# A change to a kernel

A Trainium2 kernel in raw Bass. Each change is traced through the code before it is run; then its result is given, and at the end why.

## The inputs

The reference program's inputs, by name, type and shape:

~~~text
dense_ctx: float32 [1024, 16]
ids: int32 [1024, 50]
tbl_0: float32 [1250, 300]
tbl_1: float32 [1250, 300]
tbl_2: float32 [1250, 300]
tbl_3: float32 [1000, 300]
tbl_4: float32 [1250, 300]
tbl_5: float32 [1250, 300]
tbl_6: float32 [1000, 300]
tbl_7: float32 [12500, 300]
tbl_8: float32 [1000, 300]
tbl_9: float32 [12500, 300]
tbl_10: float32 [1250, 300]
tbl_11: float32 [1000, 300]
tbl_12: float32 [1250, 300]
tbl_13: float32 [1000, 300]
tbl_14: float32 [1250, 300]
tbl_15: float32 [1250, 300]
tbl_16: float32 [1250, 300]
tbl_17: float32 [1000, 300]
tbl_18: float32 [12500, 300]
tbl_19: float32 [12500, 300]
tbl_20: float32 [1250, 300]
tbl_21: float32 [12500, 300]
tbl_22: float32 [1250, 300]
tbl_23: float32 [1250, 300]
tbl_24: float32 [1250, 300]
tbl_25: float32 [12500, 300]
tbl_26: float32 [1250, 300]
tbl_27: float32 [1000, 300]
tbl_28: float32 [1250, 300]
tbl_29: float32 [1250, 300]
tbl_30: float32 [1000, 300]
tbl_31: float32 [1250, 300]
tbl_32: float32 [1000, 300]
tbl_33: float32 [1000, 300]
tbl_34: float32 [1000, 300]
tbl_35: float32 [1000, 300]
tbl_36: float32 [1250, 300]
tbl_37: float32 [1250, 300]
tbl_38: float32 [1250, 300]
tbl_39: float32 [1000, 300]
tbl_40: float32 [1000, 300]
tbl_41: float32 [1000, 300]
tbl_42: float32 [1000, 300]
tbl_43: float32 [1000, 300]
tbl_44: float32 [1000, 300]
tbl_45: float32 [1000, 300]
tbl_46: float32 [1000, 300]
tbl_47: float32 [1000, 300]
tbl_48: float32 [1000, 300]
tbl_49: float32 [1000, 300]
r_label_embedding: float32 [1024, 200, 300]
W_top1: float32 [216, 512]
b_top1: float32 [512]
W_top2: float32 [512, 256]
b_top2: float32 [256]
W_top3: float32 [256, 1]
L0_rec_w1: float32 [300, 8]
L0_rec_b1: float32 [8]
L0_rec_w2: float32 [8, 1]
L0_rec_w3: float32 [300, 8]
L0_rec_b3: float32 [8]
L0_rec_w4: float32 [8, 1]
L0_rec_w5: float32 [600, 300]
L0_rec_b5: float32 [300]
L0_rec_w6: float32 [300, 300]
L0_rec_b6: float32 [300]
L0_rec_w7: float32 [44850, 300]
L0_rec_b7: float32 [300]
L0_rec_w8: float32 [600, 300]
L0_rec_b8: float32 [300]
L0_rec_v: float32 [300, 4]
~~~

## The kernel

This version passes the check below. Parts that the changes do not touch are left out, as marked.

~~~python
import concourse.bass as bass
import numpy as np
from concourse import mybir
BATCH, FEATS, EMB, KEYS = 1024, 50, 300, 200
DENSE, HID1, HID2, RANK, ATT = 16, 512, 256, 4, 8
VOCAB = [1250, 1250, 1250, 1000, 1250, 1250, 1000, 12500, 1000, 12500, 1250, 1000, 1250, 1000, 1250,
         1250, 1250, 1000, 12500, 12500, 1250, 12500, 1250, 1250, 1250, 12500, 1250, 1000, 1250, 1250,
         1000, 1250, 1000, 1000, 1000, 1000, 1250, 1250, 1250, 1000] + [1000] * 10
ROWS = sum(VOCAB)
PAD = float(np.float32(-2 ** 32 + 1))
LEAST = float(np.finfo(np.float32).min)
P = 128
BT = BATCH // P
CH = EMB // 3
HALF = P // 2
XT = FEATS // 2
XW = EMB + 1
PARTS, PSAM = 4, 16
ROUNDS = 6
BLOCK = [0, 5, 9, 13, 17, 21, 25]
NXB = len(BLOCK) - 1
GROUPS, BLK, SUB = 5, 30, 15
WIN = 2 * BLK
LEFT = 11
TILES_C = WIN + LEFT
KT = GROUPS * TILES_C
NPAIR = (KT + 1) // 2
H2W = EMB + 100
NEARBY = 8
ORDER = []
for n_ in range(WIN):
    ORDER.append(("window", n_))
    if n_ % 5 == 4 and n_ // 5 < LEFT:
        ORDER.append(("left", n_ // 5))
JOIN = [0, 125, 224, 316, 390, 511, 601, 685]
END = [j + KT for j in JOIN]
NSTEP = max(END)
FROM = 331
NF, NH = 6, 7
AHEAD = {1: 16, 2: 10, 3: 6, 4: 6}
AHEAD_IN = 5
LEFT_AHEAD = 5
LA = max(AHEAD.values())
NS = 4
WS, HS = 5, 3
GAP = 9
ZK = 5
ZT = KEYS // ZK
ZR = 5
Z_RATE = {4: 2.8, 3: 1.6, 2: 2.4, 1: 1.7, 0: 5.0}
TAIL, TOP = 5, 4
JOINS = [4] + [2] * (BT - 1)
LAST_IN = [j - 1 for j in JOINS]
H_UNITS = 3
FIRST_JOINS, WINS_IN = 2, 3
ATT_STEPS = 13
SWAPS = 3
STAGES, WEIGHED, POOL_FROM = 4, 4, 8
ROWS_FIRST = 22
BESIDE = {2: 32, 3: 37, 4: 31, 5: 30, 6: 22, 7: 18, 8: 20, 9: 24, 10: 19, 11: 17,
          12: 18, 13: 14, 14: 16, 15: 17, 16: 12, 17: 14}
BEGIN = {n_: sum(BESIDE[a] for a in range(2, n_)) for n_ in range(2, 19)}
ACC, ABANK, OUT8, POOLED, MISC = 0, 4, 6, 6, 7
FOLD = 0
def row_of(s, t, e):
    return 64 * t + 32 * s + e
def feature(c, s, t, e):
    return 150 * s + BLK * c + SUB * t + e
def split_index(n):
    s, r = divmod(n, BLK)
    return s, r // SUB, r % SUB
def left_pairs():
    out = [(BLK * s + a, BLK * s + b) for s in range(2) for a in range(BLK) for b in range(a + 1, BLK)]
    out += [(a, BLK + b) for a in range(NEARBY, BLK) for b in range(NEARBY, BLK)]
    return out
def pair_indices():
# ... lines 77 to 80 left out
    for c in range(GROUPS):
        for a, (kind, n) in enumerate(ORDER):
            k = TILES_C * c + a
            if kind == "window":
# ... lines 85 to 87 left out
                ok[k] = True
                if s == 1 and SUB * t + e < NEARBY:
                    ok[k, 4 * BLK:] = False
            else:
                for p, (x, y) in enumerate(pairs[P * n:P * (n + 1)]):
                    i[k, p], j[k, p], ok[k, p] = feature(c, *split_index(x)), feature(c, *split_index(y)), True
    return i, j, ok
def selectors():
    one = np.zeros((P, WIN), np.float32)
    for n in range(WIN):
        r = row_of(*split_index(n))
        one[[r, r + SUB], n] = 1
    both = np.zeros((P, LEFT, 2, P), np.float32)
    for n, (x, y) in enumerate(left_pairs()):
        for a, f in enumerate((x, y)):
            r = row_of(*split_index(f))
            both[[r, r + SUB], n // P, a, n % P] = 1
    return np.concatenate([one, both.reshape(P, -1), np.eye(P, dtype=np.float32)], axis=1)
def active(s):
    return sorted((t for t in range(BT) if JOIN[t] <= s < END[t]), key=lambda t: SLOT[t])
def slots():
    out = {}
    for t in range(BT):
        held = {out[a]: END[a] for a in range(t)}
        free = [b for b in range(NS) if held.get(b, -GAP) + GAP <= JOIN[t]]
        out[t] = min(free, key=lambda b: (held.get(b, -1), b))
    return out
SLOT = slots()
BEFORE = {t: max([a for a in range(t) if SLOT[a] == SLOT[t]], default=None) for t in range(BT)}
OUT_BANK = [OUT8 if t in BEFORE.values() else ACC + SLOT[t] for t in range(BT)]
def runs(s):
    out, n = [], 0
    at = [SLOT[t] for t in active(s)]
    while n < len(at):
        m = n + 1
        while m < len(at) and (m == n + 1 or at[m] - at[m - 1] == at[n + 1] - at[n]):
            m += 1
        step = at[n + 1] - at[n] if m - n > 1 else 1
        out.append((n, slice(at[n], at[m - 1] + 1, step), m - n))
        n = m
    return out
def tile_of(s):
    c, a = divmod(s % KT, TILES_C)
    return c, ORDER[a][0], ORDER[a][1]
def left_count(s):
    full, a = divmod(s, TILES_C)
    return full * LEFT + sum(kind == "left" for kind, _ in ORDER[:a])
def left_step(n):
    full, m = divmod(n, LEFT)
    return full * TILES_C + ORDER.index(("left", m))
FULL_AT, FULL_FREE = [], []
at_, holder_ = 0, [None] * (NF * NS)
for s_ in range(NSTEP):
# ... lines 141 to 146 left out
BUNCH, BUNCH_OF = [], []
for s_ in range(NSTEP):
# ... lines 149 to 152 left out
ISSUE, MADE_AT = [], {}
# ... lines 154 to 159 left out
PAIR_BEGIN = [s for s in range(NSTEP) if s % KT % 2 == 0]
PAIR_END = [min(b + 1, b // KT * KT + KT - 1) for b in PAIR_BEGIN]
SPLIT_PAIRS = [q for q, b in enumerate(PAIR_BEGIN)
               if b >= FROM and len(active(b)) == len(active(PAIR_END[q])) >= NS - 1]
SPLIT_STEP = [False] * NSTEP
for q_ in SPLIT_PAIRS:
    SPLIT_STEP[PAIR_BEGIN[q_]:PAIR_END[q_] + 1] = [True] * (PAIR_END[q_] + 1 - PAIR_BEGIN[q_])
SPLIT_SUM = [sum(SPLIT_STEP[:s_ + 1]) for s_ in range(NSTEP)]
def is_split(s):
    return SPLIT_STEP[s]
def split_steps(s):
    return SPLIT_SUM[s]
def pair_at(s):
    return PAIR_BEGIN.index(s if s in PAIR_BEGIN else s - 1)
def on_pool(r):
    return r % (3 if len(active(PAIR_BEGIN[SPLIT_PAIRS[r]])) == NS else 2) != 0
def low_counts(r):
    n = sum(on_pool(a) for a in range(r + 1))
    return n, r + 1 - n
def plan():
    taken, at = set(), {}
    lefts = {ISSUE[p] - LEFT_AHEAD for p in range(NSTEP) if tile_of(p)[1] == "left"}
    def place(key, s):
        while s in taken or s in lefts:
            s += 1
        taken.add(s)
        at[key] = s
        return s
# ... lines 188 to 203 left out
        assert s + WINS_IN <= ISSUE[JOIN[t]], (t, s, JOIN[t])
    for u in range(FIRST_JOINS, JOINS[0]):
        place(("join", 0, u), 3 * (u - FIRST_JOINS) + 2 - LA)
    for u in range(TAIL - H_UNITS):
        place(("tail", 0, H_UNITS + u), 3 * u)
    dots, fin = {}, {}
    s, t, done, credit = 0, 0, 0, 0.0
    zend = {}
    while t < BT:
        a = len(fin)
        if a < BT and s >= END[a] + 1 and (a == 0 or s > fin[a - 1]) and (
                a == 0 or OUT_BANK[a] != OUT8 or s > zend.get(a - 1, s)):
            fin[a] = place(("fin", a, 0), s) + 2
        if t in fin and s > fin[t]:
            credit = min(credit + Z_RATE[len(active(s + AHEAD[4]))], 8.0)
            n = min(int(credit), KEYS - done)
            credit -= n
            if n:
                dots[s] = (t, done, done + n)
            done += n
            if done == KEYS:
                zend[t] = s
                b = max(s, NSTEP + 3) + 1
                for u in range(TOP):
                    b = place(("top", t, u), b) + 1
                t, done = t + 1, 0
        s += 1
    loops = max([s, *at.values()]) + 1
    return at, split_at, fin, dots, zend, loops
UNIT_AT, HSPLIT_AT, FIN_AT, DOTS, ZEND, LOOPS = plan()
UNITS_OF = {}
for key_, s_ in UNIT_AT.items():
    UNITS_OF.setdefault(s_, []).append(key_)
LEFT_AT = {}
for p_ in range(NSTEP):
    if tile_of(p_)[1] == "left":
        in_ = max([UNIT_AT["join", t_, LAST_IN[t_]] + 1 for t_ in active(p_) if t_ > 0], default=-LA)
        LEFT_AT.setdefault(min(max(ISSUE[p_] - LEFT_AHEAD, in_, -LA), ISSUE[p_]), []).append(p_)
UNIT = {}
for key_ in [("tail", 0, u_) for u_ in range(H_UNITS)] + [("join", 0, u_) for u_ in range(FIRST_JOINS)]:
    UNIT[key_] = len(UNIT)
for s_ in range(-LA, LOOPS):
    for p_ in LEFT_AT.get(s_, ()):
        UNIT["left", p_, 0] = len(UNIT)
    for key_ in UNITS_OF.get(s_, ()):
        UNIT[key_] = len(UNIT)
def window_of(s):
    c, kind, m = tile_of(s)
    return c + GROUPS * split_index(m)[0] if kind == "window" else -1
FIRST_USE = {next(s for s in range(KT) if window_of(s) >= 4 * u_ - GROUPS): u_ for u_ in range(FIRST_JOINS, JOINS[0])}
assert all(UNIT_AT["join", 0, u_] < ISSUE[s_] for s_, u_ in FIRST_USE.items())
CHUNK_AT = {}
for s_, (t_, a_, b_) in DOTS.items():
    for k_ in range(a_, b_):
        if k_ % ZK == ZK - 1:
            CHUNK_AT[t_ * ZT + k_ // ZK] = s_
def beside(s):
    for n in range(2, 18):
        if BEGIN[n] <= s < BEGIN[n] + BESIDE[n]:
            return n, s - BEGIN[n], BESIDE[n]
    return None
def share(total, parts, n):
    return range(total * n // parts, total * (n + 1) // parts)
def block_of(t):
    return max(t - 1, 0) // PARTS
def build(nc, t_table, t_ids, t_offs, t_le, t_w7, t_vi, t_vj, t_att, t_w5, t_w6, t_w8,
          t_wt1, t_bt1, t_wt2, t_bt2, t_wt3, t_dense, t_ident, t_sel, t_mask, t_pick, out):
    f32, f32r, i32 = mybir.dt.float32, mybir.dt.float32r, mybir.dt.int32
    ALU, ACT, AX = mybir.AluOpType, mybir.ActivationFunctionType, mybir.AxisListType
    from contextlib import ExitStack
    ctx = ExitStack()
    with ctx:
        top = 16512
        def sb(name, shape, dt=f32, at=None):
            nonlocal top
            size = 4 * int(np.prod(shape[1:]))
            size = -(-size // 32) * 32
            if at is None:
                at = top
                top += size
            ends[name] = at + size
            return nc.alloc_sbuf_tensor_at(name, shape, dt, offset=at)
        ends = {}
        def sem(name):
            return ctx.enter_context(nc.semaphore(name))
# ... lines 289 to 296 left out
        out8 = sb("out8", [P, BT, EMB])
# ... lines 298 to 318 left out
        le = sb("le", [P, ZR, ZK, EMB], at=ends["w7L"])
# ... lines 320 to 329 left out
        zc = sb("zc", [P, BT, KEYS + DENSE], at=small)
# ... lines 331 to 359 left out
        ps = ctx.enter_context(nc.psum_tensor("ps", [P, 8, 512], f32))
# ... lines 361 to 369 left out
        le_in = [sem(f"le_in{g}") for g in range(ZR)]
# ... lines 371 to 389 left out
        rsum_done = sem("rsum_done")
        q_done = sem("q_done")
        hs_high = sem("hs_high")
        hs_low = sem("hs_low")
        spread_i = sem("spread_i")
        product = sem("product")
        high = sem("high")
        low = sem("low")
        high_w7 = sem("high_w7")
        low_w7_pool = sem("low_w7_pool")
        low_w7_dve = sem("low_w7_dve")
        summed = sem("summed")
        f7_out = sem("f7_out")
        out8_mm = sem("out8_mm")
        zdone = sem("zdone")
        unit_mm = sem("unit_mm")
        unit_ev = sem("unit_ev")
        def cols(n, m):
            return slice(n * P, (n + m) * P)
        def shared(p, n, m):
            at = (p - BUNCH[BUNCH_OF[p]][0]) * len(active(p)) + n
            return slice(at * P, (at + m) * P)
        def ring(p, n, m):
            return slice((FULL_AT[p] + n) * P, (FULL_AT[p] + n + m) * P)
        rows_out = nc.dram_tensor("rows_out", (BT, EMB + P, P), f32).ap()
        block = ctx.enter_context(nc.Block())
        @block.sync
        def _(sp):
            for dst, src in ((ids[:, :], t_ids), (offs[:, :], t_offs), (w2rep[:, :, :], t_att[:, :, 0:P]),
                             (w1row[:, :, :], t_att[:, :, P:P + XW]), (sel[:, :], t_sel), (mask[:, :, :], t_mask),
                             (ident[:, :], t_ident)):
                sp.dma_start(dst, src).then_inc(att_in, 16)
            sp.dma_start(stage[:, :], t_pick).then_inc(stage_in, 16)
            sp.wait_ge(x_in[0][0], 16 * BLOCK[1])
            sp.dma_start(vi, t_vi).then_inc(v_in, 16)
            sp.dma_start(vj, t_vj).then_inc(v_in, 16)
            sp.wait_ge(x_in[0][NXB - 1], 16 * PARTS)
            for dst, src, done in ((w6T, t_w6, fold_in), (w8, t_w8, fold_in), (w5, t_w5, const_in)):
                sp.dma_start(dst[0:CH, :, :], src[0:CH, :, :]).then_inc(done, 16)
                sp.dma_start(dst[CH:CH + 1, :, :], src[CH:CH + 1, :, :]).then_inc(done, 16)
            for dst, src in ((bt1[:, :], t_bt1), (bt2[:, :], t_bt2), (wt3[:, :], t_wt3)):
                sp.dma_start(dst, src).then_inc(const_in, 16)
            def load_w7(n):
                if n >= WS:
                    if n - WS in SPLIT_PAIRS:
                        r = SPLIT_PAIRS.index(n - WS)
                        if on_pool(r):
                            sp.wait_ge(low_w7_pool, low_counts(r)[0])
                        else:
                            sp.wait_ge(low_w7_dve, low_counts(r)[1])
                    else:
                        sp.wait_ge(summed, PAIR_END[n - WS] + 1)
                kp = PAIR_BEGIN[n] % KT // 2
                sp.dma_start(w7[:, n % WS, :, :].rearrange("p k u -> p (k u)"), t_w7[kp, :, :]
                             ).then_inc(w7_in[n % WS], 16)
            def load_le(c):
                if c >= ZR:
                    sp.wait_ge(zdone, c - ZR + 1)
                else:
                    sp.wait_ge(pooled, 2 * BT * NXB)
                t, a = divmod(c, ZT)
                sp.dma_start(le[:, c % ZR, :, :].rearrange("p k u -> p (k u)"),
                             t_le[t * P:(t + 1) * P, a * ZK * EMB:(a + 1) * ZK * EMB]).then_inc(le_in[c % ZR], 16)
            ahead = 2 * WS - 2
            first_le = max(FROM, UNIT_AT["tail", BT - 1, TAIL - 1]) + 20
            n, c = 0, 0
            for s in range(-LA - ahead, LOOPS):
                while n < len(PAIR_BEGIN) and PAIR_BEGIN[n] <= s + ahead:
                    load_w7(n)
                    n += 1
                if s == first_le:
                    sp.wait_ge(unit_ev, UNIT["tail", BT - 1, TAIL - 1] + 1)
                    sp.dma_start(wt1[:, :, :], t_wt1).then_inc(dense_in, 16)
                    sp.dma_start(wt2[:, :, :], t_wt2).then_inc(dense_in, 16)
                    sp.dma_start(zc[:, :, KEYS:], t_dense.rearrange("(t p) c -> p t c", p=P)).then_inc(dense_in, 16)
                while c < BT * ZT and s >= first_le and (c < ZR or CHUNK_AT[c - ZR] <= s):
                    load_le(c)
                    c += 1
                for t in range(BT):
                    if s == UNIT_AT["top", t, TOP - 1] + 1:
                        sp.wait_ge(unit_ev, UNIT["top", t, TOP - 1] + 1)
                        sp.dma_start(out[:, t * P:(t + 1) * P], yrow[:, t % 2, :]).then_inc(y_out[t % 2], 16)
            for t in range(BT):
                if UNIT_AT["top", t, TOP - 1] + 1 >= LOOPS:
                    sp.wait_ge(unit_ev, UNIT["top", t, TOP - 1] + 1)
                    sp.dma_start(out[:, t * P:(t + 1) * P], yrow[:, t % 2, :]).then_inc(y_out[t % 2], 16)
            for n in range(2):
                sp.wait_ge(y_out[n], BT // 2 * 16)
        @block.gpsimd
        def _(pool):
            nc.gpsimd.memset(padrow[:, :], PAD).then_inc(init_done, 1)
            nc.gpsimd.memset(x[:, :, :, EMB:XW], 1.0).then_inc(init_done, 1)
            nc.gpsimd.memset(hs[:, :, :].bitcast(f32), 0.0).then_inc(init_done, 1)
            nc.gpsimd.memset(lone_at[:, :, :], LEAST).then_inc(init_done, 1)
            nc.gpsimd.memset(neg_at[:, :, :], LEAST).then_inc(init_done, 1)
            pool.wait_ge(att_in, 7 * 16)
            for n in range(2 * BT):
                slot = n % 2
                if n >= 2:
                    pool.wait_ge(pooled, (n - 2) * NXB + 1)
                nc.gpsimd.tensor_tensor(idx[:, slot, :], ids[:, n * XT:(n + 1) * XT], offs[:, :],
                                        ALU.add).then_inc(idx_ready, 1)
                pool.wait_ge(idx_ready, n + 1)
                for b in range(NXB):
                    if n >= 2 and b:
                        pool.wait_ge(pooled, (n - 2) * NXB + b + 1)
                    for t in range(BLOCK[b], BLOCK[b + 1]):
                        nc.gpsimd.indirect_dma_start(
                            out=x[:, slot, t, 0:EMB], out_offset=None, in_=t_table,
                            in_offset=bass.IndirectOffsetOnAxis(ap=idx[:, slot, t:t + 1], axis=0),
                        ).then_inc(x_in[slot][b], 16)
            def low_part(p):
                n = len(active(p)) * P
                pool.wait_ge(high, split_steps(p))
                if split_steps(p) > NH:
                    pool.wait_ge(summed, p - NH + 1)
                nc.gpsimd.tensor_tensor(crossL[:, p % NH, 0:n], full[:, ring(p, 0, len(active(p)))],
                                        crossH[:, p % NH, 0:n].bitcast(f32), ALU.subtract).then_inc(low, 1)
            def low_weights(r):
                m = SPLIT_PAIRS[r]
                pool.wait_ge(high_w7, r + 1)
                nc.gpsimd.tensor_tensor(w7L[:, r % HS, :, :], w7[:, m % WS, :, :],
                                        w7H[:, r % HS, :, :].bitcast(f32), ALU.subtract).then_inc(low_w7_pool, 1)
            for s in range(-LA, NSTEP):
                for r, m in enumerate(SPLIT_PAIRS):
                    if PAIR_BEGIN[m] - 3 == s and on_pool(r):
                        low_weights(r)
                for p in MADE_AT.get(s, ()):
                    if is_split(p):
                        low_part(p)
        @block.vector
        def _(dve):
            def scores(n, ts):
                slot = n % 2
                for t in ts:
                    if t == 0 and n > 0:
                        dve.wait_ge(es_done, n)
                    if t in BLOCK:
                        m = BLOCK.index(t)
                        dve.wait_ge(x_in[slot][m], (n // 2 + 1) * 16 * (BLOCK[m + 1] - BLOCK[m]))
                    if n > 0 or t > 1:
                        dve.wait_ge(score_step, n * XT + (t - 1))
                    for head in range(2):
                        last = nc.vector.scalar_tensor_tensor(
                            junkv[:, 2 * ((t + slot) % 2) + head, :], x[:, slot, t, 0:EMB], 1.0,
                            wv[:, head, 0:EMB], ALU.mult, ALU.mult, accum_out=score[:, head, t:t + 1])
                    last.then_inc(score_step, 1)
            def maxima(n, stage):
                done = n * ATT_STEPS
                rest = es[:, :, 1:XT].rearrange("p h (f j) -> p h j f", j=PARTS)
                if stage == 0:
                    dve.wait_ge(abs_done, (n + 1) * XT)
                    nc.vector.tensor_scalar(iszero[:, :], absum[:, :], 0.0, None, ALU.is_equal).then_inc(att_step, 1)
                    dve.wait_ge(att_step, done + 1)
                    dve.wait_ge(es_done, n + 1)
                    nc.vector.nop(nofuse=True)
                    for head in range(2):
                        last = nc.vector.copy_predicated(es[:, head, :], iszero[:, :], padrow[:, :])
                    last.then_inc(att_step, 1)
                    dve.wait_ge(att_step, done + 2)
                    nc.vector.reduce_max(mx[:, :, :], rest, AX.X).then_inc(att_step, 1)
                elif stage == 1:
                    dve.wait_ge(swap_step, n * SWAPS + 1)
                    nc.vector.tensor_tensor(lone[:, :], lone[:, :], es[:, :, 0], ALU.max).then_inc(att_step, 1)
                    dve.wait_ge(att_step, done + 4)
                    lv = lone[:, :]
                    lv = bass.AP(lv.tensor, lv.offset, [lv.ap[0], [1, 2], [0, PARTS]])
                    nc.vector.copy_predicated(lone_at[:, :, :], mask[:, :, :], lv).then_inc(att_step, 1)
                    dve.wait_ge(att_step, done + 5)
                    nc.vector.tensor_tensor(mx[:, :, :], mx[:, :, :], lone_at[:, :, :], ALU.max).then_inc(att_step, 1)
                elif stage == 2:
                    dve.wait_ge(swap_step, n * SWAPS + 2)
                    nc.vector.tensor_tensor(mx[:, :, :], mx[:, :, :], mxo[:, :, :], ALU.max).then_inc(att_step, 1)
                else:
                    dve.wait_ge(swap_step, n * SWAPS + 3)
                    nc.vector.tensor_tensor(mx[:, :, :], mx[:, :, :], mxo[:, :, :], ALU.max).then_inc(att_step, 1)
                    dve.wait_ge(att_step, done + 8)
                    nc.vector.stream_shuffle(mxo[:, :, :], mx[:, :, :], [a ^ PSAM for a in range(32)]
                                             ).then_inc(att_step, 1)
                    dve.wait_ge(att_step, done + 9)
                    nc.vector.tensor_tensor(mx[:, :, :], mx[:, :, :], mxo[:, :, :], ALU.max).then_inc(att_step, 1)
                    dve.wait_ge(att_step, done + 10)
                    nc.vector.tensor_scalar(negmax[:, :, :], mx[:, :, :], -1.0, None, ALU.mult).then_inc(att_step, 1)
                    dve.wait_ge(att_step, done + 11)
                    nc.vector.copy_predicated(neg_at[:, :, :], mask[:, :, :], negmax[:, :, :]).then_inc(att_step, 1)
                    dve.wait_ge(att_step, done + 12)
                    nc.vector.reduce_max(neg_lone[:, :], neg_at[:, :, :], AX.X).then_inc(att_step, 1)
            def reciprocal(n):
                dve.wait_ge(pooled, (n + 1) * NXB)
                nc.vector.reciprocal(rsum[:, n % 2:n % 2 + 1], ps[:, POOLED, EMB:XW]).then_inc(rsum_done, 1)
            def spread(n):
                dve.wait_ge(ew_done, n + 1)
                if n > 0:
                    dve.wait_ge(pooled, n * NXB)
                e = ew[:, :, 0:1]
                v = sel[:, 0:HALF]
                nc.vector.tensor_tensor(
                    pm[:, 0:P].rearrange("p (j h b) -> p j h b", j=PARTS, h=2),
                    bass.AP(e.tensor, e.offset, [e.ap[0], [0, PARTS], [XT, 2], [0, PSAM]]),
                    bass.AP(v.tensor, v.offset, [v.ap[0], [PSAM, PARTS], [0, 2], [1, PSAM]]),
                    ALU.mult).then_inc(lone_done, 1)
            def spread_rest(n):
                e = ew[:, :, 1:2]
                v = sel[:, HALF:HALF + PSAM]
                nc.vector.tensor_tensor(
                    pm[:, P:].rearrange("p (t h b) -> p t h b", h=2, b=PSAM),
                    bass.AP(e.tensor, e.offset, [e.ap[0], [1, XT - 1], [XT, 2], [0, PSAM]]),
                    bass.AP(v.tensor, v.offset, [v.ap[0], [0, XT - 1], [0, 2], [1, PSAM]]),
                    ALU.mult).then_inc(pm_done, 1)
            def low_half(t):
                dve.wait_ge(hs_high, t + 1)
                hv = h2[:, t, 0:EMB].rearrange("p (s a e) -> p a s e", s=2, e=SUB)
                sv = hs[:, :, :].rearrange("p c (t s e) -> p (c t) s e", t=2, s=2)
                nc.vector.tensor_tensor(sv[:, :, :, SUB:2 * SUB], hv, sv[:, :, :, 0:SUB].bitcast(f32),
                                        ALU.subtract).then_inc(hs_low, 1)
            def products(p):
# ... lines 606 to 619 left out
                if kind == "left":
                    dve.wait_ge(unit_ev, UNIT["left", p, 0] + 1)
                    n = len(active(p))
                    last = nc.vector.scalar_tensor_tensor(
                        full[:, ring(p, 0, n)], ps[:, ABANK + BUNCH_OF[p] % 2, shared(p, 0, n)],
                        gate[:, p % KT:p % KT + 1], bsel[:, left_count(p) % 2, cols(0, n)], ALU.mult, ALU.mult)
                else:
                    g = c + GROUPS * split_index(m)[0]
                    for n, at, w in runs(p):
                        last = nc.vector.scalar_tensor_tensor(
                            full[:, ring(p, n, w)].rearrange("p (t b) -> p t b", b=P),
                            ps[:, ABANK + BUNCH_OF[p] % 2, shared(p, n, w)].rearrange("p (t b) -> p t b", b=P),
                            gate[:, p % KT:p % KT + 1], wins[:, at, g, :], ALU.mult, ALU.mult)
                last.then_inc(product, 1)
            def low_weights(r):
                m = SPLIT_PAIRS[r]
                dve.wait_ge(high_w7, r + 1)
                nc.vector.tensor_tensor(w7L[:, r % HS, :, :], w7[:, m % WS, :, :],
                                        w7H[:, r % HS, :, :].bitcast(f32), ALU.subtract).then_inc(low_w7_dve, 1)
            def key_scores(t, a, b):
                for k in range(a, b):
                    c = t * ZT + k // ZK
                    if k == 0:
                        dve.wait_ge(out8_mm, t + 1)
                        if t == 0:
                            dve.wait_ge(unit_ev, UNIT["tail", BT - 1, TAIL - 1] + 1)
                    if k % ZK == 0:
                        dve.wait_ge(le_in[c % ZR], (c // ZR + 1) * 16)
                    last = nc.vector.scalar_tensor_tensor(
                        le[:, c % ZR, k % ZK, :], le[:, c % ZR, k % ZK, :], 1.0, ps[:, OUT_BANK[t], 0:EMB],
                        ALU.mult, ALU.mult, accum_out=zc[:, t, k:k + 1])
                    if k % ZK == ZK - 1:
                        last.then_inc(zdone, 1)
            nc.vector.memset(qT[96:CH + 1, 0, :, :], 1.0).then_inc(init_done, 1)
            dve.wait_ge(wv_ready, 1)
            dve.wait_ge(init_done, 6)
            scores(0, range(ROWS_FIRST))
            dve.wait_ge(v_in, 32)
            nc.vector.tensor_tensor(vi, vi, vj, ALU.mult).then_inc(g_step, 1)
            dve.wait_ge(g_step, 1)
            nc.vector.reduce_sum(gate[:, :], vi.rearrange("p (t c) -> p t c", c=RANK), AX.X).then_inc(g_step, 1)
# ... lines 661 to 697 left out
        def _(act):
            def absolutes(n, ts):
                slot = n % 2
                for t in ts:
                    if t in BLOCK:
                        m = BLOCK.index(t)
                        act.wait_ge(x_in[slot][m], (n // 2 + 1) * 16 * (BLOCK[m + 1] - BLOCK[m]))
                    if t == 0 and n > 0:
                        act.wait_ge(att_step, (n - 1) * ATT_STEPS + 1)
                    if n > 0 or t > 0:
                        act.wait_ge(abs_done, n * XT + t)
                    nc.scalar.activation(junka[:, :], x[:, slot, t, 0:EMB], ACT.Abs,
                                         accum_out=absum[:, t:t + 1]).then_inc(abs_done, 1)
            def exp_scores(n):
                act.wait_ge(score_step, (n + 1) * XT)
                if n > 0:
                    act.wait_ge(ew_done, n)
                for head in range(2):
                    last = nc.scalar.activation(es[:, head, :], score[:, head, :], ACT.Exp,
                                                bias=wv[:, head, EMB:XW])
                last.then_inc(es_done, 1)
            def swap(n, stage):
                done = n * ATT_STEPS
                if stage == 0:
                    act.wait_ge(att_step, done + 2)
                    nc.scalar.activation(lone[0:HALF, :], es[HALF:P, :, 0], ACT.Copy)
                    last = nc.scalar.activation(lone[HALF:P, :], es[0:HALF, :, 0], ACT.Copy)
                elif stage == 1:
                    act.wait_ge(att_step, done + 6)
                    nc.scalar.activation(mxo[0:HALF, :, :], mx[HALF:P, :, :], ACT.Copy)
                    last = nc.scalar.activation(mxo[HALF:P, :, :], mx[0:HALF, :, :], ACT.Copy)
                else:
                    act.wait_ge(att_step, done + 7)
                    for a in range(4):
                        b = a ^ 1
# ... lines 733 to 735 left out
            def exp_weights(n):
                act.wait_ge(att_step, (n + 1) * ATT_STEPS)
                if n > 0:
                    act.wait_ge(lone_done, n)
                    act.wait_ge(pm_done, n)
                for head in range(2):
                    for j in range(PARTS):
                        nc.scalar.activation(ew[:, head, 1 + j:XT:PARTS], es[:, head, 1 + j:XT:PARTS], ACT.Exp,
                                             bias=negmax[:, head, j:j + 1])
                    last = nc.scalar.activation(ew[:, head, 0:1], es[:, head, 0:1], ACT.Exp,
                                                bias=neg_lone[:, head:head + 1])
                last.then_inc(ew_done, 1)
            def spread(n, samples):
                if samples[0] == 0:
                    act.wait_ge(ew_done, n + 1)
                    if n > 0:
                        act.wait_ge(pooled, n * NXB)
                for b in samples:
                    last = nc.scalar.activation(
                        pm[:, P:].rearrange("p (t h b) -> p t h b", h=2, b=PSAM)[:, :, :, b],
                        ew[:, :, 1:XT].rearrange("p h t -> p t h"), ACT.Copy, scale=sel[:, HALF + b:HALF + b + 1])
                if samples[-1] == PSAM - 1:
                    last.then_inc(pm_done, 1)
            def normalise(n):
                act.wait_ge(rsum_done, n + 1)
                nc.scalar.activation(q[:, n % 2, :], ps[:, POOLED, 0:EMB],
                                     ACT.Copy, scale=rsum[:, n % 2:n % 2 + 1]).then_inc(q_done, 1)
            def tail_unit(t, j):
                blocks = ps[0:CH, MISC, 0:3 * P].rearrange("p (c b) -> p c b", c=3)
# ... lines 765 to 791 left out
            def high_half(t):
                act.wait_ge(unit_ev, UNIT["tail", t, H_UNITS - 1] + 1)
                if t > 0:
                    act.wait_ge(unit_ev, UNIT["join", t - 1, LAST_IN[t - 1]] + 1)
                act.wait_ge(init_done, 6)
                hv = h2[:, t, 0:EMB].rearrange("p (s a e) -> p a s e", s=2, e=SUB)
                sv = hs[:, :, :].rearrange("p c (t s e) -> p (c t) s e", t=2, s=2)
                nc.scalar.activation(sv[:, :, :, 0:SUB], hv, ACT.Copy).then_inc(hs_high, 1)
            def join_unit(t, j):
                act.wait_ge(unit_mm, UNIT["join", t, j] + 1)
# ... lines 802 to 822 left out
            def fin_unit(t):
                act.wait_ge(unit_mm, UNIT["fin", t, 0] + 1)
                if t > 0:
                    act.wait_ge(out8_mm, t)
                nc.scalar.activation(featT, ps[0:CH, MISC, 0:3 * P].rearrange("p (c b) -> p c b", c=3),
                                     ACT.Copy).then_inc(unit_ev, 1)
            def top_unit(t, j):
                act.wait_ge(unit_mm, UNIT["top", t, j] + 1)
                if j == 0:
                    last = nc.scalar.activation(zT[:, :, :], ps[0:108, MISC, 0:2 * P]
                                                .rearrange("p (c b) -> p c b", c=2), ACT.Copy)
                elif j == TOP - 1:
                    if t >= 2:
                        act.wait_ge(y_out[t % 2], t // 2 * 16)
                    last = nc.scalar.activation(yrow[0:1, t % 2, :], ps[0:1, MISC, 0:P], ACT.Copy)
                else:
                    dst, b_, n = ((y1, bt1, HID1 // P), (y2, bt2, HID2 // P))[j - 1]
                    for c in range(n):
                        last = nc.scalar.activation(dst[:, c, :], ps[:, MISC, c * P:(c + 1) * P], ACT.Relu,
                                                    bias=b_[:, c:c + 1])
                last.then_inc(unit_ev, 1)
            def unit(kind, t, j):
                if kind == "tail":
                    tail_unit(t, j)
                elif kind == "join":
                    join_unit(t, j)
                elif kind == "fin":
                    fin_unit(t)
                else:
                    top_unit(t, j)
            def left_rows(p):
                act.wait_ge(unit_mm, UNIT["left", p, 0] + 1)
                m = left_count(p)
                if m >= 2:
                    act.wait_ge(product, left_step(m - 2) + 1)
                n = len(active(p)) * P
                nc.scalar.activation(bsel[:, m % 2, 0:n], ps[:, MISC, 0:n], ACT.Copy).then_inc(unit_ev, 1)
            def high_part(p):
                n = len(active(p)) * P
                act.wait_ge(product, p + 1)
                if split_steps(p) > NH:
                    act.wait_ge(summed, p - NH + 1)
                elif split_steps(p) == 1:
                    act.wait_ge(pooled, 2 * BT * NXB)
                nc.scalar.activation(crossH[:, p % NH, 0:n], full[:, ring(p, 0, len(active(p)))], ACT.Copy).then_inc(high, 1)
            def high_weights(r):
                m = SPLIT_PAIRS[r]
                act.wait_ge(w7_in[m % WS], (m // WS + 1) * 16)
                if r >= HS:
                    act.wait_ge(summed, PAIR_END[SPLIT_PAIRS[r - HS]] + 1)
                elif r == 0:
                    act.wait_ge(pooled, 2 * BT * NXB)
                nc.scalar.activation(w7H[:, r % HS, :, :], w7[:, m % WS, :, :], ACT.Copy).then_inc(high_w7, 1)
            def f7_rows(t):
                act.wait_ge(summed, END[t])
                nc.scalar.activation(h2[:, t, 0:EMB], ps[:, ACC + SLOT[t], 0:EMB], ACT.Copy).then_inc(f7_out, 1)
            act.wait_ge(stage_in, 16)
            nc.scalar.activation(pick[:, :], stage[:, :], ACT.Copy).then_inc(picked, 1)
            act.wait_ge(wv_mm, 1)
            nc.scalar.activation(wv[:, :, :], ps[:, 0:2, 0:XW], ACT.Copy).then_inc(wv_ready, 1)
            act.wait_ge(wv_ready, 1)
            absolutes(0, range(XT))
            exp_scores(0)
            for piece in range(SWAPS):
                swap(0, piece)
            exp_weights(0)
            absolutes(1, range(ROWS_FIRST))
            normalise(0)
            act.wait_ge(fold_mm, 1)
            nc.scalar.activation(w68[:, 0, :], ps[0:CH + 1, FOLD, 0:EMB], ACT.Copy)
            nc.scalar.activation(w68[0:CH, 1:3, :], ps[0:CH, FOLD + 1:FOLD + 3, 0:EMB], ACT.Copy).then_inc(folded, 1)
            absolutes(1, range(ROWS_FIRST, XT))
            exp_scores(1)
# ... lines 896 to 907 left out
            for s in range(-LA, LOOPS):
# ... lines 909 to 916 left out
                if beside(s):
                    n, i, size = beside(s)
                    if 2 <= n - 1 < 2 * BT:
# ... lines 920 to 923 left out
                        if WEIGHED <= i < POOL_FROM:
                            spread(n - 1, share(PSAM, POOL_FROM - WEIGHED, i - WEIGHED))
                    if 2 <= n - 2 < 2 * BT and i == 0:
                        normalise(n - 2)
                    if n < 2 * BT:
                        absolutes(n, share(XT, size, i))
                        if i == size - 1:
                            exp_scores(n)
                for t in range(1, BT):
                    if HSPLIT_AT[t] == s:
                        high_half(t)
                for key in UNITS_OF.get(s, ()):
                    unit(*key)
                for t in range(BT):
                    if END[t] == s:
                        f7_rows(t)
        @block.tensor
        def _(pe):
            pe.wait_ge(att_in, 7 * 16)
            for head in range(2):
                last = nc.tensor.matmul(ps[:, head, 0:XW], w2rep[:, head, :], w1row[:, head, :],
                                        start=True, stop=True)
            last.then_inc(wv_mm, 1)
            def pool_rows(n, rounds):
                parts = pm[:, P:].rearrange("p (t m) -> p t m", m=2 * PSAM)
                for f in rounds:
                    if f == 0:
                        pe.wait_ge(pm_done, n + 1)
                        pe.wait_ge(lone_done, n + 1)
                        if n > 0:
                            pe.wait_ge(q_done, n)
                        nc.tensor.matmul(ps[:, POOLED, 0:XW], pm[:, 0:P], x[:, n % 2, 0, :], start=True, stop=False)
                    for j in range(PARTS):
                        t = PARTS * f + j
                        last = nc.tensor.matmul(ps[32 * j:32 * (j + 1), POOLED, 0:XW], parts[:, t, :],
                                                x[:, n % 2, 1 + t, :], start=False, stop=(f == ROUNDS - 1),
                                                tile_position=(0, 32 * j))
                    last.then_inc(pooled, 1)
            def fold_weights():
                pe.wait_ge(fold_in, 4 * 16)
                for a in range(3):
                    rows = slice(0, CH + 1) if a == 0 else slice(a * CH + 1, (a + 1) * CH + 1)
# ... lines 966 to 974 left out
            def ready(u):
                if u > 0:
                    pe.wait_ge(unit_ev, u)
            def transposes(src):
                for c in range(3):
                    last = nc.tensor.transpose(ps[0:CH, MISC, c * P:(c + 1) * P],
                                               src[:, c * CH:(c + 1) * CH], ident[:, :])
                return last
            def small_products(terms):
                for a, (lhs, rhs) in enumerate(terms):
                    last = nc.tensor.matmul(ps[:, MISC, 0:EMB], lhs, rhs, start=(a == 0), stop=(a == len(terms) - 1))
                return last
            def tail_unit(t, j):
                ready(UNIT["tail", t, j])
                rows = [CH + 1, CH, CH]
                if j == 0:
                    pe.wait_ge(q_done, t * 2 + 2)
                if j < 2:
                    last = transposes(q[:, j, :])
# ... lines 994 to 1002 left out
            def join_unit(t, j):
                ready(UNIT["join", t, j])
                if j == 0:
                    pe.wait_ge(hs_low, t + 1)
                for n in range(4):
                    b = 4 * j + n
                    if b < GROUPS:
                        last = nc.tensor.matmul(ps[:, MISC, n * P:(n + 1) * P], hs[:, b, :], unity, start=True, stop=True)
                    elif t == 0 and b < 3 * GROUPS:
                        w = (BLK * (b - GROUPS) + BLK) % EMB
                        last = nc.tensor.transpose(ps[:, MISC, n * P:(n + 1) * P], h2[:, t, w:w + P], ident[:, :])
                last.then_inc(unit_mm, 1)
            def fin_unit(t):
                ready(UNIT["fin", t, 0])
                pe.wait_ge(f7_out, t + 1)
                transposes(h2[:, t, 0:EMB]).then_inc(unit_mm, 1)
            def finish_out8(t):
                pe.wait_ge(unit_ev, UNIT["fin", t, 0] + 1)
                if t == 0:
                    pe.wait_ge(q_done, 2 * BT)
                if t > 0 and OUT_BANK[t] == OUT8:
                    pe.wait_ge(zdone, t * ZT)
                nc.tensor.matmul(ps[:, OUT_BANK[t], 0:EMB], ident[:, :], out8[:, t, :], start=True, stop=False)
                for c in range(3):
                    last = nc.tensor.matmul(ps[:, OUT_BANK[t], 0:EMB], featT[:, c, :], w8[0:CH, 3 + c, :], start=False,
                                            stop=(c == 2))
                last.then_inc(out8_mm, 1)
            def top_unit(t, j):
                ready(UNIT["top", t, j])
                if j == 0:
                    pe.wait_ge(zdone, (t + 1) * ZT)
                    pe.wait_ge(dense_in, 48)
                    for c in range(2):
                        last = nc.tensor.transpose(ps[0:108, MISC, c * P:(c + 1) * P],
                                                   zc[:, t, c * 108:(c + 1) * 108], ident[:, :])
                elif j == TOP - 1:
                    for k in range(HID2 // P):
                        last = nc.tensor.matmul(ps[0:1, MISC, 0:P], wt3[:, k:k + 1], y2[:, k, :],
                                                start=(k == 0), stop=(k == HID2 // P - 1))
                else:
                    src, w, kn, mn = ((zT, wt1, 2, HID1 // P), (y1, wt2, HID1 // P, HID2 // P))[j - 1]
                    for m in range(mn):
                        for k in range(kn):
                            last = nc.tensor.matmul(ps[:, MISC, m * P:(m + 1) * P], w[:, k, m * P:(m + 1) * P],
                                                    src[:, k, :], start=(k == 0), stop=(k == kn - 1))
                last.then_inc(unit_mm, 1)
            def unit(kind, t, j):
                if kind == "tail":
                    tail_unit(t, j)
                elif kind == "join":
                    join_unit(t, j)
                elif kind == "fin":
                    fin_unit(t)
                else:
                    top_unit(t, j)
            def left_features(p):
                c, kind, m = tile_of(p)
                ready(UNIT["left", p, 0])
                lhs = pick[:, WIN + (2 * m + 1) * P:WIN + (2 * m + 2) * P]
                for n, at, w in runs(p):
                    last = nc.tensor.matmul(ps[:, MISC, cols(n, w)].rearrange("p (t b) -> p t b", b=P),
                                            lhs, hT2[:, at, c, :], start=True, stop=True)
                last.then_inc(unit_mm, 1)
            def features(p):
                c, kind, m = tile_of(p)
                for t in range(BT):
                    if JOIN[t] == p:
                        pe.wait_ge(unit_ev, UNIT["join", t, 1] + 1)
                if kind == "left":
                    lhs = pick[:, WIN + 2 * m * P:WIN + (2 * m + 1) * P]
# ... lines 1073 to 1075 left out
                if BUNCH_OF[p] >= 2:
                    pe.wait_ge(product, BUNCH[BUNCH_OF[p] - 2][-1] + 1)
                for n, at, w in runs(p):
                    last = nc.tensor.matmul(ps[:, ABANK + BUNCH_OF[p] % 2, shared(p, n, w)]
                                            .rearrange("p (t b) -> p t b", b=P), lhs, hT2[:, at, c, :], start=True, stop=True)
                last.then_inc(spread_i, 1)
            def add(s):
                tiles = active(s)
                for t in tiles:
                    if JOIN[t] == s and BEFORE[t] is not None:
                        pe.wait_ge(f7_out, BEFORE[t] + 1)
                m, k = pair_at(s), s % KT % 2
                if is_split(s):
                    r = SPLIT_PAIRS.index(m)
                    if s == PAIR_BEGIN[m]:
                        if on_pool(r):
                            pe.wait_ge(low_w7_pool, low_counts(r)[0])
                        else:
                            pe.wait_ge(low_w7_dve, low_counts(r)[1])
                    pe.wait_ge(high, split_steps(s))
                    wh, wl = w7H[:, r % HS, k, :], w7L[:, r % HS, k, :]
                    for n, t in enumerate(tiles):
                        for w in (wh, wl):
                            nc.tensor.matmul(ps[:, ACC + SLOT[t], 0:EMB], crossH[:, s % NH, cols(n, 1)], w,
                                             start=(s == JOIN[t] and w is wh), stop=False)
                    pe.wait_ge(low, split_steps(s))
                    for n, t in enumerate(tiles):
                        last = nc.tensor.matmul(ps[:, ACC + SLOT[t], 0:EMB], crossL[:, s % NH, cols(n, 1)], wh,
                                                start=False, stop=(s == END[t] - 1))
                else:
                    if s == PAIR_BEGIN[m]:
                        pe.wait_ge(w7_in[m % WS], (m // WS + 1) * 16)
                    pe.wait_ge(product, s + 1)
                    for n, t in enumerate(tiles):
                        last = nc.tensor.matmul(ps[:, ACC + SLOT[t], 0:EMB], full[:, ring(s, n, 1)],
                                                w7[:, m % WS, k, :], start=(s == JOIN[t]), stop=(s == END[t] - 1))
                last.then_inc(summed, 1)
            pe.wait_ge(wv_ready, 1)
            pe.wait_ge(init_done, 6)
            pool_rows(0, range(ROUNDS))
            fold_weights()
            pool_rows(1, range(ROUNDS))
            pe.wait_ge(const_in, 5 * 16)
            pe.wait_ge(folded, 1)
            for j in range(H_UNITS):
                tail_unit(0, j)
            pe.wait_ge(picked, 1)
            for j in range(FIRST_JOINS):
                join_unit(0, j)
# ... lines 1125 to 1139 left out
def kernel(**inputs):
# ... lines 1141 to 1145 left out
    row = lo * EMB - lo * (lo + 1) // 2 + (hi - lo - 1)
# ... lines 1147 to 1150 left out
    v = a["L0_rec_v"]
    def rows(index):
        r = v[index]
        r[~ok] = 0
        return r[:KT].transpose(1, 0, 2).reshape(P, KT * RANK)
# ... lines 1156 to 1168 left out
    def chunks(w, b):
        m = a["L0_rec_" + w].reshape(-1, CH, EMB).transpose(1, 0, 2)
        more = np.zeros((1,) + m.shape[1:], np.float32)
        more[0, 0] = a["L0_rec_" + b]
        return np.concatenate([m, more], axis=0)
# ... lines 1174 to 1178 left out
    arrays = {
# ... lines 1180 to 1193 left out
        "sel": np.concatenate([np.tile(np.eye(HALF, dtype=np.float32), (2, 1)),
                               np.tile(np.eye(PSAM, dtype=np.float32), (8, 1))], axis=1),
# ... lines 1196 to 1200 left out
    for name, arr in arrays.items():
        arr = np.ascontiguousarray(arr)
        named[f"in_{name}"] = arr
        args.append(nc.dram_tensor(f"in_{name}", arr.shape, mybir.dt.from_np(arr.dtype), kind="ExternalInput").ap())
    args.append(nc.dram_tensor("out_y", (1, BATCH), mybir.dt.float32, kind="ExternalOutput").ap())
# ... lines 1206 to 1209 left out
~~~

## The check

Each version is built for the chip and then run in the instruction-level simulator with its race detector on. The run must end, and the outputs must be finite and agree with the reference within bounds. A version can fail by a data race, a semaphore race, a deadlock, NaN or inf, wrong values, a read of memory that it has not written, or a refusal by the build. The simulator fills memory that was never written with NaN and refuses most reads of bytes that still belong to an earlier tile.

## Change 1, to the kernel above

~~~diff
--- before.py
+++ after.py
@@ -48,6 +48,7 @@
 ZT = KEYS // ZK
 ZR = 5
 Z_RATE = {4: 2.8, 3: 1.6, 2: 2.4, 1: 1.7, 0: 5.0}
+Z_SHARED = [t * ZT + a for t in range(BT - 3, BT) for a in range(ZT) if a % 4 == 1]
 TAIL, TOP = 5, 4
 JOINS = [4] + [2] * (BT - 1)
 LAST_IN = [j - 1 for j in JOINS]
@@ -103,6 +104,11 @@
             r = row_of(*split_index(f))
             both[[r, r + SUB], n // P, a, n % P] = 1
     return np.concatenate([one, both.reshape(P, -1), np.eye(P, dtype=np.float32)], axis=1)
+def scored(t):
+    return [k for k in range(KEYS) if t * ZT + k // ZK not in Z_SHARED]
+def chunk_counts(c):
+    n = sum(a <= c for a in Z_SHARED)
+    return c + 1 - n, n
 def active(s):
     return sorted((t for t in range(BT) if JOIN[t] <= s < END[t]), key=lambda t: SLOT[t])
 def slots():
@@ -216,12 +222,12 @@
             fin[a] = place(("fin", a, 0), s) + 2
         if t in fin and s > fin[t]:
             credit = min(credit + Z_RATE[len(active(s + AHEAD[4]))], 8.0)
-            n = min(int(credit), KEYS - done)
+            n = min(int(credit), len(scored(t)) - done)
             credit -= n
             if n:
-                dots[s] = (t, done, done + n)
+                dots[s] = (t, scored(t)[done:done + n])
             done += n
-            if done == KEYS:
+            if done == len(scored(t)):
                 zend[t] = s
                 b = max(s, NSTEP + 3) + 1
                 for u in range(TOP):
@@ -253,10 +259,12 @@
 FIRST_USE = {next(s for s in range(KT) if window_of(s) >= 4 * u_ - GROUPS): u_ for u_ in range(FIRST_JOINS, JOINS[0])}
 assert all(UNIT_AT["join", 0, u_] < ISSUE[s_] for s_, u_ in FIRST_USE.items())
 CHUNK_AT = {}
-for s_, (t_, a_, b_) in DOTS.items():
-    for k_ in range(a_, b_):
+for s_, (t_, keys_) in DOTS.items():
+    for k_ in keys_:
         if k_ % ZK == ZK - 1:
             CHUNK_AT[t_ * ZT + k_ // ZK] = s_
+for c_ in Z_SHARED:
+    CHUNK_AT[c_] = CHUNK_AT[c_ + 2]
 def beside(s):
     for n in range(2, 18):
         if BEGIN[n] <= s < BEGIN[n] + BESIDE[n]:
@@ -402,6 +410,9 @@
         f7_out = sem("f7_out")
         out8_mm = sem("out8_mm")
         zdone = sem("zdone")
+        row_out = sem("row_out")
+        zmul = sem("zmul")
+        zsum = sem("zsum")
         unit_mm = sem("unit_mm")
         unit_ev = sem("unit_ev")
         def cols(n, m):
@@ -444,7 +455,10 @@
                              ).then_inc(w7_in[n % WS], 16)
             def load_le(c):
                 if c >= ZR:
-                    sp.wait_ge(zdone, c - ZR + 1)
+                    if c - ZR in Z_SHARED:
+                        sp.wait_ge(zsum, chunk_counts(c - ZR)[1])
+                    else:
+                        sp.wait_ge(zdone, chunk_counts(c - ZR)[0])
                 else:
                     sp.wait_ge(pooled, 2 * BT * NXB)
                 t, a = divmod(c, ZT)
@@ -517,6 +531,14 @@
                 for p in MADE_AT.get(s, ()):
                     if is_split(p):
                         low_part(p)
+            for a, c in enumerate(Z_SHARED):
+                t = c // ZT
+                pool.wait_ge(le_in[c % ZR], (c // ZR + 1) * 16)
+                pool.wait_ge(row_out, t - Z_SHARED[0] // ZT + 1)
+                row = out8[:, t, :]
+                nc.gpsimd.tensor_tensor(le[:, c % ZR, :, :], le[:, c % ZR, :, :],
+                                        bass.AP(row.tensor, row.offset, [row.ap[0], [0, ZK], [1, EMB]]),
+                                        ALU.mult).then_inc(zmul, 1)
         @block.vector
         def _(dve):
             def scores(n, ts):
@@ -636,11 +658,13 @@
                 dve.wait_ge(high_w7, r + 1)
                 nc.vector.tensor_tensor(w7L[:, r % HS, :, :], w7[:, m % WS, :, :],
                                         w7H[:, r % HS, :, :].bitcast(f32), ALU.subtract).then_inc(low_w7_dve, 1)
-            def key_scores(t, a, b):
-                for k in range(a, b):
+            def key_scores(t, keys):
+                for k in keys:
                     c = t * ZT + k // ZK
                     if k == 0:
                         dve.wait_ge(out8_mm, t + 1)
+                        if any(c // ZT == t for c in Z_SHARED):
+                            dve.wait_ge(row_out, t - Z_SHARED[0] // ZT + 1)
                         if t == 0:
                             dve.wait_ge(unit_ev, UNIT["tail", BT - 1, TAIL - 1] + 1)
                     if k % ZK == 0:
@@ -876,6 +900,16 @@
             def f7_rows(t):
                 act.wait_ge(summed, END[t])
                 nc.scalar.activation(h2[:, t, 0:EMB], ps[:, ACC + SLOT[t], 0:EMB], ACT.Copy).then_inc(f7_out, 1)
+            def score_row(t):
+                act.wait_ge(out8_mm, t + 1)
+                nc.scalar.activation(out8[:, t, :], ps[:, OUT_BANK[t], 0:EMB], ACT.Copy).then_inc(row_out, 1)
+            def sum_keys(c):
+                act.wait_ge(zmul, Z_SHARED.index(c) + 1)
+                t, a = divmod(c, ZT)
+                for k in range(ZK):
+                    last = nc.scalar.activation(le[:, c % ZR, k, :], le[:, c % ZR, k, :], ACT.Copy,
+                                                accum_out=zc[:, t, a * ZK + k:a * ZK + k + 1])
+                last.then_inc(zsum, 1)
             act.wait_ge(stage_in, 16)
             nc.scalar.activation(pick[:, :], stage[:, :], ACT.Copy).then_inc(picked, 1)
             act.wait_ge(wv_mm, 1)
@@ -937,6 +971,11 @@
                 for t in range(BT):
                     if END[t] == s:
                         f7_rows(t)
+                    if FIN_AT[t] == s and any(c // ZT == t for c in Z_SHARED):
+                        score_row(t)
+                for c in Z_SHARED:
+                    if CHUNK_AT[c] == s:
+                        sum_keys(c)
         @block.tensor
         def _(pe):
             pe.wait_ge(att_in, 7 * 16)
@@ -1021,7 +1060,7 @@
                 if t == 0:
                     pe.wait_ge(q_done, 2 * BT)
                 if t > 0 and OUT_BANK[t] == OUT8:
-                    pe.wait_ge(zdone, t * ZT)
+                    pe.wait_ge(zdone, chunk_counts(t * ZT - 1)[0])
                 nc.tensor.matmul(ps[:, OUT_BANK[t], 0:EMB], ident[:, :], out8[:, t, :], start=True, stop=False)
                 for c in range(3):
                     last = nc.tensor.matmul(ps[:, OUT_BANK[t], 0:EMB], featT[:, c, :], w8[0:CH, 3 + c, :], start=False,
@@ -1030,7 +1069,9 @@
             def top_unit(t, j):
                 ready(UNIT["top", t, j])
                 if j == 0:
-                    pe.wait_ge(zdone, (t + 1) * ZT)
+                    pe.wait_ge(zdone, chunk_counts((t + 1) * ZT - 1)[0])
+                    if any(c // ZT == t for c in Z_SHARED):
+                        pe.wait_ge(zsum, chunk_counts((t + 1) * ZT - 1)[1])
                     pe.wait_ge(dense_in, 48)
                     for c in range(2):
                         last = nc.tensor.transpose(ps[0:108, MISC, c * P:(c + 1) * P],
~~~

### Trace

**Step 1. The diff, in order.**
- `Z_SHARED`: chunks of tiles 5 to 7 with `a % 4 == 1`.
- `scored`, `chunk_counts`: keys left to the vector engine, and counts of unshared and shared chunks.
- `plan`: `dots[s]` becomes `(t, list)`; a tile ends at `len(scored(t))`.
- `CHUNK_AT`: shared chunk c takes the step of c + 2.
- Semaphores `row_out`, `zmul`, `zsum`.
- `load_le`: waits `zsum` or `zdone` by chunk kind.
- Pool: after its step loop, multiplies `le` chunks in place by `out8[:, t, :]`.
- `key_scores`: takes a key list; waits `row_out`.
- Scalar engine: `score_row` (PSUM to `out8`) and `sum_keys` (`le` to `zc`).
- Tensor engine: waits in `finish_out8` and `top_unit` recounted.

**Step 2. Numbers.** KEYS = 200 and ZK = 5 give ZT = 40. `Z_SHARED` is 201, 205, ..., 237, 241, ..., 277, 281, ..., 317: thirty chunks. `scored(5)` has 150 keys and starts with k = 0, since a = 0 is not shared. It contains only whole chunks, so `if k % ZK == 0` and `if k % ZK == ZK - 1` still meet both ends of each. `chunk_counts(200)` is (201, 0), `chunk_counts(201)` is (201, 1), `chunk_counts(202)` is (202, 1), `chunk_counts(319)` is (290, 30). The vector engine increments `zdone` 290 times. The counts agree.

**Step 3. Slots and banks.** KT = 5 × 71 = 355, so END = 355, 480, 579, 671, 745, 866, 956, 1040. Tiles 0 to 3 take slots 0 to 3. Tile 4 (join 390, 355 + 9 passed) takes 0, tile 5 (511 against 489) takes 1, tile 6 (601 against 588) takes 2, tile 7 (685 against 680) takes 3. `BEFORE.values()` holds 0 to 3, so those use bank 6 and tiles 4 to 7 use banks 0 to 3. The `OUT8` wait in `finish_out8` concerns only t ≤ 3, where its count is unchanged: t = 3 gives 120.

**Step 4. Can `score_row` collide in PSUM or on `out8`?** It waits `act.wait_ge(out8_mm, t + 1)`, which the last matmul of `finish_out8(t)` raises. PE matmuls complete in order, as the Trainium skill's tensor engine page states, so the earlier read of `out8[:, t, :]` and the writes of bank 1, 2 or 3 are over. The remaining reader of that bank is `key_scores`. PSUM collisions include two reads by different engines (the skill's PSUM page), so the order of these two reads matters. At k = 0 the vector engine now waits `row_out, t - Z_SHARED[0] // ZT + 1`, that is t − 4: 1, 2, 3. That line puts its first read after the copy. Banks 1, 2, 3 have no later accumulating tile. While tile 6 is scored from bank 2, the copy for tile 7 reads bank 3.

**Step 5. Does Pool reach its multiplies in time, given that they follow its whole loop to step 1039?** This is the dangerous place: if a low part for a step later than `sum_keys` were still pending, Pool would wait on `high` from a scalar engine that waits on `zmul`. Pool blocks only for split steps. A split pair needs `len(active(b)) >= NS - 1`, thus three tiles. From 745 to 865 tiles 5, 6, 7 are active; at 866 only two remain. The last split step is therefore at most 865. Tile 5 cannot be scored before `fin[5]`, whose search requires `s >= END[a] + 1`, 867, and then adds 2; dots need `s > fin[t]`, so at least 870. The scalar engine issues the parts for step 865 ahead of that step, before it meets `sum_keys(201)`. Steps without split make Pool skip, so no cycle forms.

**Step 6. Ring `le`, first trip.** Chunk 201 sits in slot 1. Its load waits `zdone` ≥ 197 for chunk 196. Pool waits `le_in[1]` ≥ 41 × 16 and `row_out` ≥ 1, multiplies, and raises `zmul` to 1. `sum_keys(201)` waits 1, runs five copies in place, and the last raises `zsum` to 1. The load of 206 waits `zsum` ≥ 1. ScalarE is strict FIFO, so the fifth completion stands for the five. The vector engine next touches slot 1 at chunk 206 after `le_in[1]` ≥ 42 × 16, which cannot start before the Pool read is over. Every pair of accesses to the slot is ordered.

**Step 7. Middle and last trips.** Chunk 241 is index 10: `zmul` 11, `row_out` 2, and load 246 waits `zsum` 11. Chunk 317 is index 29, and its load waits for 312 (unshared; 312 = 280 + 32). No load 322 exists. `top_unit(7, 0)` waits `zdone` 290 and `zsum` 30; for t = 5 it waits 230 and 10. All `zc` columns of the tile are then written, the shared ones at `a * ZK + k`. For t < 5 the `zsum` wait is omitted, rightly.

**Step 8. Could sync and the scalar engine block each other?** `CHUNK_AT[c] = CHUNK_AT[c + 2]` exists in the same tile, since a ≤ 37. `sum_keys(c)` needs the load of c, issued at `CHUNK_AT[c - ZR]` or at the earlier loads' step, no later than the step of chunk c + 2. Load 206 goes out at the step of 203, before the dot of 206 is due, or in the same step. A sync wait for `yrow` at step s concerns a unit at s − 1, and loads for sums up to that step have already gone. `top` units lie after `zend[t]`, the step of the last sum (a = 37 at the step of a = 39). No cycle appears.

**Step 9. Does the `score_row` wait block the tensor engine?** `score_row(t)` stands after the units of step `FIN_AT[t]`, two steps after the `fin` unit was placed, so `unit_ev` for `fin` has been issued. The line that calls `finish_out8` is left out, as are the step loop of the vector engine and its call of `key_scores`. The two-element `DOTS` entry suits a starred call; that line is not printed.

**Step 10. Legality.** Pool's operands are SBUF only: `le` as [128, 5, 300] and `out8` with a zero step in a later dimension, partitions from dim 0. All are fp32. `ACT.Copy` with an accumulator output is an ACTIVATE form the skill's ScalarE page describes. `absolutes` shows `accum_out` overwriting per call. In place with the same access pattern is safe on a streaming copy. Three more semaphores and no new buffer.

**Step 11. First write to `zc` by the scalar engine.** `zc` lies over a reused region. The vector engine's guard is the `tail` wait at t = 0. The scalar engine reaches `zc` after `out8_mm` ≥ 6, and `finish_out8` for t = 3 waited `zdone` 120, which follows that guard. The order carries over.

**Step 12. Weighing.** No fault stands in the printed lines. The riskiest new access is Pool's in-place multiply behind its whole loop; the split limit at 866 and `s >= END[a] + 1` close it, and `row_out` closes the bank read. The remaining doubt is the unprinted step loops. The forecast is that it passes.

Verdict before the run: it passes the check (chance of passing: 87 in 100).

### Result

The version passed the check. It also gave the right result on a Trainium2 chip.

## Why change 1 passed

A near version failed with a data race:

~~~text
PsumBankConflict: PSUM bank conflict (core 0): DVE READ(ps) and the earlier Activation READ(ps) both use PSUM bank 1, partitions 0-31, and nothing orders them: the earlier instruction is Activation instruction #2026 and engine DVE is only synchronized with Activation instructions through #2025.
Prior Instruction I-16990 : ACT Activation wait:S[out8_mm]>=6 out=[dt.float32@out8_56_set+1500:[[2400, 128], [1, 300]]] in=[dt.float32@ps_set+512:[[4096, 128], [1, 300]], 0, 1, 0] func=ActivationFunctionType.Copy  update:S[row_out]++1
[cut]
~~~

From that version to this one:

~~~diff
--- before.py
+++ after.py
@@ -664,4 +664,6 @@
                     if k == 0:
                         dve.wait_ge(out8_mm, t + 1)
+                        if any(c // ZT == t for c in Z_SHARED):
+                            dve.wait_ge(row_out, t - Z_SHARED[0] // ZT + 1)
                         if t == 0:
                             dve.wait_ge(unit_ev, UNIT["tail", BT - 1, TAIL - 1] + 1)
~~~

The riskiest place is `OUT_BANK[t]` for tiles 5 to 7, now read by two engines. `score_row(t)` copies `ps[:, OUT_BANK[t], 0:EMB]` on the scalar engine, and `key_scores` reads the same bank on the vector engine. Both wait for `out8_mm` at t + 1, and with that wait alone both could start at once.

The line that orders them is `dve.wait_ge(row_out, t - Z_SHARED[0] // ZT + 1)`. With `Z_SHARED[0] // ZT` = 201 // 40 = 5 it waits for 1, 2, 3, and the copy itself carries `.then_inc(row_out, 1)`.

The near version lacks exactly that wait and its `if`. Its message names the pair's prior instruction: the Activation I-16990 waits `out8_mm`>=6, reads `ps_set+512` (bank 1) and writes `out8_56_set+1500`, which is 5 × 300, so tile 5. The DVE read of bank 1 is synchronized only through #2025, one short of #2026.

The rule is in the message and in the Trainium skill's PSUM page: two engines on one bank and quadrant collide, read against read included. The other new hazard, Pool's multiply of `le`, is ordered by `le_in`, `row_out`, `zmul` and `zsum`.

The trace in hindsight. The forecast was right, and step 4 decided it: it named the two reads of one bank, recalled that reads collide, and closed on the `row_out` wait that the near version lacks. Recounted: 150 keys, 290 and 30 increments, slots and banks, 867 and 870, 230 and 10.

Step 5 leaned on left-out lines for how far ahead the scalar engine issues its parts. Step 9 admitted that the `finish_out8` call and the vector engine's step loop are unprinted. Step 10's safety of the in-place copy was asserted without a cited rule. The pass settles these doubts for the simulator, and the correct chip result agrees.

To carry over. To carry over: when a change gives a second engine a read of a PSUM bank that another engine already reads, check that something orders one reader's first read after the other's, as the vector engine's wait on the scalar engine's own increment `row_out` does here; a shared wait on the producer orders neither reader against the other.
